# A change to a kernel

A Trainium2 kernel in raw Bass. Each change is traced through the code before it is run; then its result is given, and at the end why.

## The inputs

From the reference program:

~~~python
kernel_name = 'mk_prb_d2_jaxref_r8_67abf5'
~~~

The reference program's inputs, by name, type and shape:

~~~text
L0_attn_x_q: float32 [16, 256, 128]
L0_attn_w_q: float32 [16, 64, 128]
L0_attn_w_k: float32 [16, 64, 128]
L0_attn_w_v: float32 [16, 64, 128]
L0_attn_w_o: float32 [1024, 128]
L0_ffn_router_w: float32 [8, 128]
L0_ffn_w_gate: float32 [8, 128, 512]
L0_ffn_w_up: float32 [8, 128, 512]
L0_ffn_w_down: float32 [8, 512, 128]
L1_attn_Wq: float32 [128, 128]
L1_attn_Wk: float32 [128, 128]
L1_attn_Wv: float32 [256, 128]
L1_attn_Wg: float32 [256, 128]
L1_attn_Wo: float32 [128, 256]
L1_attn_gnorm_w: float32 [64]
L1_ffn_Wqkv: float32 [6, 128, 3072]
L1_ffn_q_scale: float32 [6, 64]
L1_ffn_k_scale: float32 [6, 64]
L1_ffn_Wo: float32 [6, 1024, 128]
L1_ffn_ln_g: float32 [6, 128]
L1_ffn_ln_b: float32 [6, 128]
L1_ffn_W1: float32 [6, 128, 682]
L1_ffn_b1: float32 [6, 682]
L1_ffn_W2: float32 [6, 341, 128]
L1_ffn_b2: float32 [6, 128]
~~~

## The kernel

This version passes the check below. Parts that the changes do not touch are left out, as marked.

~~~python
from contextlib import ExitStack
import numpy as np
import concourse.bass as bass
from concourse import mybir
F32 = mybir.dt.float32
BF16 = mybir.dt.bfloat16
ACT = mybir.ActivationFunctionType
ALU = mybir.AluOpType
AX = mybir.AxisListType
P = 128
SEQS, TOKENS, D = 16, 256, 128
BLOCKS = SEQS * TOKENS // P
BPS = TOKENS // P
LN_EPS = 1e-5
MASKED = -1e30
LN_EXP = "natural_log_exp_and_others"
CONSTS = {}
_at = 0
for _name, _n in (("ident", P), ("causal", 3 * P), ("rank", 256), ("ret_cos", 512), ("ret_sin", 512),
                  ("ret_decay", 4 * 3 * P), ("rotary", 512), ("band", 512), ("band_prev", 512)):
    CONSTS[_name] = (_at, _n)
    _at += _n
N_CONST = _at
def const_tables():
# ... lines 25 to 31 left out
    parts["rank"] = np.tile(8.0 - np.arange(8), (P, 32))
# ... lines 33 to 36 left out
class Memory:
    def __init__(self, nc, stack, phase):
        self.nc, self.stack, self.phase = nc, stack, phase
    def sb(self, name, shape, dt=F32):
        return self.stack.enter_context(self.nc.sbuf_tensor(f"{self.phase}_{name}", shape, dt))
    def banks(self):
        return [self.stack.enter_context(self.nc.psum_tensor(f"{self.phase}_bank{i}", [P, 512], F32)) for i in range(8)]
    def sem(self, name):
        return self.stack.enter_context(self.nc.semaphore(f"{self.phase}_{name}"))
# ... lines 46 to 62 left out
        def _(sp):
            if x_dram is not None:
                x_view = x_dram.rearrange("s (b p) f -> p (s b) f", p=P)
                for g in range(groups):
                    ks = slice(g * per, (g + 1) * per)
                    sp.dma_start(x1[:, ks, :], x_view[:, ks, :]).then_inc(x_in[g], 16)
                sp.dma_start(const[:, :], const_dram).then_inc(const_in, 16)
        @block.gpsimd
        def _(pool):
            if x_dram is not None:
                pool.memset(eps[:, :], LN_EPS).then_inc(eps_done, 1)
# ... lines 74 to 97 left out
        def _(pe):
            if x_dram is not None:
                pe.wait_ge(const_in, 16)
            ident = const[:, slice_of("ident")]
            for k in range(BLOCKS):
                pe.wait_ge(xn_done, k + 1)
                last = nc.tensor.transpose(bank[k // 4][:, k % 4 * P:(k % 4 + 1) * P], xn[:, k, :], ident)
                if k % 4 == 3:
                    last.then_inc(turned, 1)
        @block.scalar
        def _(act):
            if x_dram is not None:
                act.wait_ge(eps_done, 1)
            for g in range(groups):
                act.wait_ge(mv_done, g + 1)
                nc.scalar.activation(std[:, g * per:(g + 1) * per], mv[:, g * per:(g + 1) * per, 1],
                                     ACT.Sqrt, bias=eps[:, 0:1]).then_inc(std_done, 1)
            for q in range(8):
                act.wait_ge(turned, q + 1)
                nc.scalar.activation(xn_t[:, q * 512:(q + 1) * 512], bank[q][:, :], ACT.Copy).then_inc(copied, 1)
def slice_of(name):
    at, n = CONSTS[name]
    return slice(at, at + n)
A_HEADS, A_DIM = 16, 64
A_CHUNKS = A_HEADS // 2
A_WIDE = A_HEADS * A_DIM
def causal_attention(nc, wq_dram, wk_dram, wv_dram, wo_dram, x1, xn_t, ident_f, ident_b, causal_b,
                     for_later):
    with ExitStack() as stack:
# ... lines 127 to 151 left out
        H, C = A_HEADS, A_CHUNKS
        @block.sync
        def _(sp):
            for w, dram in ((wq, wq_dram), (wk, wk_dram), (wv, wv_dram)):
                sp.dma_start(w[:, :], dram).then_inc(w_in, 16)
            sp.dma_start(wo[:, :, :], wo_dram.rearrange("(c p) f -> p c f", p=P)).then_inc(w_in, 16)
            for i, (tile, dram) in enumerate(for_later):
                sp.dma_start(tile, dram).then_inc(later_in, 16)
            sp.wait_ge(later_in, 16 * len(for_later))
        @block.gpsimd
        def _(pool):
            nc.gpsimd.memset(q_even[A_DIM:P, :, :], 0.0).then_inc(zeros_done, 1)
            pool.wait_ge(zeros_done, 1)
            nc.gpsimd.memset(q_odd[0:A_DIM, :, :], 0.0).then_inc(zeros_done, 1)
            pool.wait_ge(zeros_done, 2)
            nc.gpsimd.tensor_copy(xs[:, :], xn_t[:, 0:TOKENS]).then_inc(xs_ready, 1)
            with pool.Fori(1, SEQS) as s:
                pool.wait_ge(v_psum, s * 4)
                nc.gpsimd.tensor_copy(xs[:, :], xn_t[:, bass.ds(s * TOKENS, TOKENS)]).then_inc(xs_ready, 1)
        @block.tensor
        def _(pe):
            def project_qk(n, c, first=False):
                if c >= 2:
                    pe.wait_ge(qk_act if c % 2 == 0 else qk_dve, n * (C // 2) + c // 2)
                elif not first:
                    pe.wait_ge(v_act if c % 2 == 0 else v_dve, n * 2)
                    pe.wait_ge(added, n * BPS)
                for i, w in enumerate((wq, wk)):
                    last = nc.tensor.matmul(proj_bank[c % 2][:, i * TOKENS:(i + 1) * TOKENS],
                                            w[:, c * P:(c + 1) * P], xs[:, :], start=True, stop=True)
                last.then_inc(qk_psum, 1)
            def project_v(n, u):
                if u < 2:
                    pe.wait_ge(qk_act if u == 0 else qk_dve, (n + 1) * (C // 2))
                else:
                    pe.wait_ge(v_act if u % 2 == 0 else v_dve, n * 2 + u // 2)
                last = nc.tensor.matmul(proj_bank[u % 2][:, :], xs[:, u // 2 * P:(u // 2 + 1) * P],
                                        wv[:, u % 2 * 512:(u % 2 + 1) * 512], start=True, stop=True)
                last.then_inc(v_psum, 1)
            def job(s, ahead):
                for t in range(H + 3):
                    if t < H:
                        c = t // 2
                        if t % 2 == 0:
                            pe.wait_ge(qk_act if c % 2 == 0 else qk_dve, s * (C // 2) + c // 2 + 1)
                        pe.wait_ge(exp_done, s * H + t)
                        sc, q = score_bank[t % 2], (q_even, q_odd)[t % 2]
# ... lines 199 to 250 left out
        def copy_qk(copy, c, done):
            src = proj_bank[c % 2]
            copy(q_even[0:A_DIM, c, :], src[0:A_DIM, 0:TOKENS], A_DIM ** -0.5)
            copy(q_odd[A_DIM:P, c, :], src[A_DIM:P, 0:TOKENS], A_DIM ** -0.5)
            copy(k_t[:, c, :], src[:, TOKENS:2 * TOKENS], 1.0).then_inc(done, 1)
        @block.scalar
        def _(act):
            def copy(out, src, scale):
                return nc.scalar.activation(out, src, ACT.Copy, scale=scale)
# ... lines 260 to 282 left out
            def copy_v(n):
                for u in (0, 2):
                    act.wait_ge(v_psum, n * 4 + u + 1)
                    nc.scalar.activation(v[:, u // 2, 0:512], proj_bank[0][:, :], ACT.Copy).then_inc(v_act, 1)
# ... lines 287 to 297 left out
            def copy(out, src, scale):
                return nc.vector.tensor_scalar(out, src, scale, None, ALU.mult)
# ... lines 300 to 331 left out
            def copy_v(n):
                for u in (1, 3):
                    dve.wait_ge(v_psum, n * 4 + u + 1)
                    nc.vector.tensor_copy(v[:, u // 2, 512:1024], proj_bank[1][:, :]).then_inc(v_dve, 1)
# ... lines 336 to 344 left out
EXPERTS, D_FF = 8, 512
FC = D_FF // P
def mixture_of_experts(nc, router_dram, x1, xn_t, const, wg, wu, wd):
    NB, E = BLOCKS, EXPERTS
    TC = 4
    CHUNKS = NB // TC
    with ExitStack() as stack:
# ... lines 352 to 365 left out
        ROUTE_STEPS = 16
        @block.sync
        def _(sp):
            sp.dma_start(rw[:, :], router_dram).then_inc(rw_in, 16)
        @block.gpsimd
        def _(pool):
            nc.gpsimd.tensor_copy(xs[:, :], xn_t[:, 0:TC * P]).then_inc(xs_ready, 1)
            with pool.Fori(1, CHUNKS) as n:
                pool.wait_ge(up_psum, n * E * FC)
                nc.gpsimd.tensor_copy(xs[:, :], xn_t[:, bass.ds(n * (TC * P), TC * P)]).then_inc(xs_ready, 1)
        @block.tensor
        def _(pe):
            def down(n, e):
                pe.wait_ge(hid_done, (n * E + e + 1) * FC)
                pe.wait_ge(added, (n * E + e - 1) * TC + 2 * TC)
                for b in range(TC):
                    for c in range(FC):
                        last = nc.tensor.matmul(down_bank[e % 2][:, b * P:(b + 1) * P], hid[:, e % 2, c, b * P:(b + 1) * P],
                                                wd[:, e, c, :], start=c == 0, stop=c == FC - 1)
                last.then_inc(down_psum, 1)
# ... lines 386 to 406 left out
        def _(act):
            act.wait_ge(route, 2)
            nc.scalar.activation(small["expo"][:, :, :], small["below"][:, :, :], ACT.Exp).then_inc(expo_done, 1)
            act.sem_inc(gate_done, 2)
            with act.Fori(0, CHUNKS) as n:
                for i in range(E * FC):
                    act.wait_ge(gate_psum, n * (E * FC) + i + 1)
                    if i >= 2:
                        act.wait_ge(hid_done, n * (E * FC) + i - 1)
                    nc.scalar.activation(gate[:, i % 2, :], gate_bank[i % 2][:, :], ACT.Silu).then_inc(gate_done, 1)
# ... lines 417 to 419 left out
            def over_experts(t):
                return t[:, :].unsqueeze(2).broadcast_to([P, NB, E])
# ... lines 422 to 457 left out
            def add_expert(n, e):
                dve.wait_ge(down_psum, n * E + e + 1)
                dve.wait_ge(added, (n * E + e) * TC + TC)
                for b in range(TC):
                    dst = x1[:, bass.ds(n * TC + b, 1), :].rearrange("p o f -> p (o f)")
                    w = s["weight"][:, bass.ds(n * TC + b, 1), e]
                    v.scalar_tensor_tensor(dst, down_bank[e % 2][:, b * P:(b + 1) * P], w, dst, ALU.mult, ALU.add).then_inc(added, 1)
# ... lines 465 to 477 left out
R_HEADS, R_DK, R_DV = 4, 32, 64
# ... lines 479 to 497 left out
def retention(nc, wqkv_dram, wg_dram, wo_dram, gnorm_dram, x1, xn_t, const, eps):
    V_WIDE = R_HEADS * R_DV
    with ExitStack() as stack:
# ... lines 501 to 534 left out
        NBH = BPS * R_HEADS
        @block.sync
        def _(sp):
            sp.dma_start(wqkv[:, :], wqkv_dram).then_inc(w_in, 16)
            sp.dma_start(wg[:, :], wg_dram).then_inc(w_in, 16)
            sp.dma_start(wo[:, :, :], wo_dram.rearrange("(c p) f -> p c f", p=P)).then_inc(w_in, 16)
            sp.dma_start(gnorm[:, :], gnorm_dram.partition_broadcast(P)).then_inc(w_in, 16)
        @block.gpsimd
        def _(pool):
            nc.gpsimd.memset(q_t[:, :, :], 0.0).then_inc(zeroed, 1)
            cos = const[:, slice_of("ret_cos")].rearrange("p (b n) -> p b n", b=BPS)
            def job(s):
                pool.wait_ge(qkv_psum, s * BPS + 1)
                nc.gpsimd.tensor_copy(xs[:, :], xn_t[:, bass.ds(s * TOKENS, TOKENS)]).then_inc(xs_ready, 1)
                pool.wait_ge(raw_ready, BPS * (s + 1))
                nc.gpsimd.tensor_tensor(part1[:, :, :], raw[:, :, :], cos, ALU.mult).then_inc(part1_done, 1)
            with pool.Fori(0, SEQS) as s:
                job(s)
# ... lines 553 to 634 left out
            def halves(t, which):
                return t.rearrange("p b (n two d) -> p two (b n) d", two=2, d=hd)[:, which]
# ... lines 637 to 666 left out
LAYERS, HEADS, DIM, WINDOW = 6, 16, 64, 32
PAIRS = HEADS // 2
HIDDEN = 341
H_ROWS = (128, 128, 85)
QK_SCALE = 8.0
VEC = {"ln_g": 0, "ln_b": 1, "b2": 2, "b_a": 3, "b_gate": 6}
N_VEC = 9
# ... lines 674 to 686 left out
def band_masks():
    i, j = np.arange(P)[:, None], np.arange(P)[None, :]
    own = np.where((j <= i) & (i - j <= WINDOW), 0.0, MASKED)
    before = np.where(i <= j[:, 0:WINDOW], 0.0, MASKED)
    return {"band": np.tile(own, (1, 4)), "band_prev": np.tile(before, (1, HEADS))}
def transformer(nc, t, y_t, const, ident_f, ident_b, eps):
    with ExitStack() as stack:
# ... lines 694 to 728 left out
        S = {n: m.sem(n) for n in (
# ... lines 730 to 738 left out
        K = 8
        def jobs(eng, body, ffn_alone, layer_start):
            with eng.Fori(0, LAYERS) as layer:
                layer_start(layer)
                body(layer, 0, layer * SEQS, False, True)
                with eng.Fori(1, SEQS - 1) as s:
                    body(layer, s, layer * SEQS + s, True, True)
                body(layer, SEQS - 1, layer * SEQS + SEQS - 1, True, False)
                ffn_alone(layer * SEQS + SEQS - 1)
        def plain_wait(eng):
            eng.wait_ge(S["zeroed"], 7)
        def units_of(slot, J):
            return 8 * J + 5 + slot, 1 if slot < 3 or slot == 7 else 0, (slot + 1) % 4
        def has_unit(slot, has_next):
            return 0 <= slot < (K if has_next else 3)
        def first_unit(u, J):
            return 8 * J + u, u // 4, u % 4
        def y_tokens(s, start, n):
            return y_t[:, bass.ds(s * TOKENS + start, n)]
# ... lines 758 to 776 left out
        def _(pool):
# ... lines 778 to 790 left out
            g.memset(ln_q[:, 1:2], float(8 * np.log(2.0))).then_inc(S["zeroed"], 1)
            pool.wait_ge(S["zeroed"], 7)
            h = D // 2
            def carry_wait():
                g.tensor_tensor(carrier[0:h, :], ones[0:h, 0:1], ones[0:h, 0:1], ALU.mult)
            def products_written(pairs, extra=0):
                pool.wait_ge(S["part1_done"], 2 * pairs + extra)
                pool.wait_ge(S["k_scaled"], pairs)
            def load_xs(s, J, b):
                pool.wait_ge(S["v_psum"], 4 * J + 2 * b + 1)
                carry_wait()
                g.tensor_copy(xs[0:h, b, :], y_t[0:h, bass.ds(s * TOKENS + b * P, P)]).then_inc(S["xs_ready"], 1)
                if b == 0:
                    g.tensor_copy(xs[h:D, 0, 1:P], y_t[h:D, bass.ds(s * TOKENS, P - 1)]).then_inc(S["xs_ready"], 1)
                else:
                    g.tensor_copy(xs[h:D, 1, :], y_t[h:D, bass.ds(s * TOKENS + P - 1, P)]).then_inc(S["xs_ready"], 1)
                pool.wait_ge(S["xs_ready"], 4 * J + 2 * b + 2)
            def unit(U, b, u):
                kind = u % 2
                pool.wait_ge(S["raw_ready"], U + 1)
                pool.wait_ge(S["rot_done"], U + 1)
                src = raw[:, u % 2, :].rearrange("p (n d) -> p n d", d=DIM)
                cos = table[:, b, 2 * kind, :].unsqueeze(1).broadcast_to([P, 8, DIM])
                g.tensor_tensor(part1[:, u % 2, :].rearrange("p (n d) -> p n d", d=DIM), src, cos, ALU.mult).then_inc(S["part1_done"], 1)
            def scale_k(U, b, u):
                pool.wait_ge(S["rot_done"], U + 3)
                pool.wait_ge(S["inv_norm_done"], U + 1)
                r = rot[:, u, :].rearrange("p (n d) -> p n d", d=DIM)
                g.tensor_tensor(r, r, norm2[:, b, u, :].unsqueeze(2).broadcast_to([P, 8, DIM]), ALU.mult).then_inc(S["k_scaled"], 1)
            def load_xf(s, J):
                pool.wait_ge(S["centred_done"], J + 1)
                pool.wait_ge(S["y_added"], J + 1)
                carry_wait()
                g.tensor_copy(xf[0:h, :], y_t[0:h, bass.ds(s * TOKENS, TOKENS)]).then_inc(S["xf_ready"], 1)
                g.tensor_copy(xf[h:D, 1:TOKENS], y_t[h:D, bass.ds(s * TOKENS, TOKENS - 1)]).then_inc(S["xf_ready"], 1)
                pool.wait_ge(S["xf_ready"], 2 * J + 2)
            def body(layer, s, J, has_ffn, has_next):
                for slot in range(K + 1):
                    if slot == 1 and has_ffn:
                        products_written(4 * J + 2, 2)
                        load_xf(s - 1, J - 1)
                    if slot == 2 and has_next:
                        products_written(4 * J + 3, 1)
                        load_xs(s + 1, J + 1, 0)
                    if has_unit(slot, has_next):
                        unit(*units_of(slot, J))
                    if slot % 2 and has_unit(slot - 1, has_next):
                        scale_k(*units_of(slot - 1, J))
                    if slot == 4 and has_next:
                        products_written(4 * J + 4, 2)
                        load_xs(s + 1, J + 1, 1)
            def layer_start(layer):
                J = layer * SEQS
                pool.wait_ge(S["ffn_added"], J + 1)
                load_xs(0, J, 0)
                load_xs(0, J, 1)
                pool.wait_ge(S["table_done"], layer + 2)
                for u in range(5):
                    unit(*first_unit(u, J))
                    if u in (2, 4):
                        scale_k(*first_unit(u - 1, J))
            def ffn_alone(F):
                products_written(4 * F + 4)
                load_xf(SEQS - 1, F)
            jobs(pool, body, ffn_alone, layer_start)
        @block.tensor
        def _(pe):
            mm = nc.tensor.matmul
            def unit_project(U, b, u, first=False):
                if not first:
                    pe.wait_ge(S["raw_ready"], U)
                half = u // 2
                at = (u % 2) * HEADS * DIM + half * 512
                mm(unit_bank[:, :], xs[:, b, :], wqkv[:, at:at + 512], start=True, stop=True).then_inc(S["unit_psum"], 1)
            def unit_turn(U, b, u, J_unit):
                if u % 2:
                    pe.wait_ge(S["k_scaled"], 4 * J_unit + 2 * b + u // 2 + 1)
                else:
                    pe.wait_ge(S["rot_done"], U + 3)
                if u % 2:
                    pe.wait_ge(S["q_even_sb"], 4 * J_unit + 2 * b + u // 2 + 2)
                    pe.wait_ge(S["q_odd_sb"], 4 * J_unit + 2 * b + u // 2 + 2)
                else:
                    pe.wait_ge(S["k_sb"], 4 * J_unit + 2 * b + u // 2 + 1)
                for i in range(4):
                    last = nc.tensor.transpose(q_turn_bank[:, i * P:(i + 1) * P], rot[:, u, i * P:(i + 1) * P], ident_f)
                last.then_inc(S["unit_turned"], 1)
            def v_project(J, u):
                b, half = u // 2, u % 2
                if u:
                    pe.wait_ge(S["v_sb"], 4 * J + u)
                at = 2 * HEADS * DIM + half * 512
                mm(v_bank[:, :], xs[:, b, :], wqkv[:, at:at + 512], start=True, stop=True).then_inc(S["v_psum"], 1)
            def scores(J, k):
                b, g4 = k // 4, k % 4
                if k % 2 == 0:
                    n = 4 * J + 2 * b + g4 // 2 + 1 + 1
                    pe.wait_ge(S["q_even_sb"], n)
                    pe.wait_ge(S["q_odd_sb"], n)
                    pe.wait_ge(S["k_sb"], n)
                pe.wait_ge(S["exp_done"], K * J + k - 1 + 2)
                sc = score_bank[k % 2]
                mm(sc[:, :], ident_b[:, :], band_b[:, :], start=True, stop=False)
                for i in range(4):
                    h = 4 * g4 + i
                    q = (q_even, q_odd)[h % 2]
                    tok = slice(b * P, (b + 1) * P)
                    last = mm(sc[:, i * P:(i + 1) * P], q[:, h // 2, tok], k_t[:, h // 2, tok], start=False, stop=i == 3)
                last.then_inc(S["scores_psum"], 1)
            def scores_before(J, has_ffn):
                for name in ("q_even_sb", "q_odd_sb"):
                    pe.wait_ge(S[name], 4 * J + 2 + 2 + 1)
                if has_ffn:
                    pe.wait_ge(S["ln_var_done"], J)
                else:
                    pe.wait_ge(S["ffn_added"], J + 1)
                mm(misc_bank[0:WINDOW, :], ident_b[:, 0:WINDOW], prev_b[:, :], start=True, stop=False)
                for h in range(HEADS):
                    q = (q_even, q_odd)[h % 2]
                    last = mm(misc_bank[0:WINDOW, h * WINDOW:(h + 1) * WINDOW], q[:, h // 2, P:P + WINDOW],
                              k_t[:, h // 2, P - WINDOW:P], start=False, stop=h == HEADS - 1)
                last.then_inc(S["prev_psum"], 1)
            def turn_probs(J, k):
                pe.wait_ge(S["probs_ready"], K * J + k + 1)
                pe.wait_ge(S["turned_sb"], K * J + k + 1)
                for i in range(4):
                    last = nc.tensor.transpose(p_turn_bank[:, i * P:(i + 1) * P], probs[:, k % 4, i, :], ident_f)
                last.then_inc(S["turned"], 1)
            def outputs(J, k):
                b, g4 = k // 4, k % 4
                if k % 2 == 0:
                    pe.wait_ge(S["o_sb"], 4 * J + k // 2 + 1)
                    pe.wait_ge(S["v_sb"], 4 * J + 2 * b + (k % 4) // 2 + 1)
                pe.wait_ge(S["turned_sb"], K * J + k + 2)
                if b:
                    pe.wait_ge(S["prev_turned"], 4 * J + k - 4 + 1)
                for i in range(4):
                    h = 4 * g4 + i
                    rows = slice(h % 2 * DIM, (h % 2 + 1) * DIM)
                    at = (h // 2 % 4) * P
                    hd = slice(h * DIM, (h + 1) * DIM)
                    last = mm(out_bank[rows, at:at + P], v[:, b, hd], probs_t[:, k % 2, i * P:(i + 1) * P], start=True, stop=b == 0)
                    if b:
                        last = mm(out_bank[rows, at:at + WINDOW], v[P - WINDOW:P, 0, hd],
                                  probs_prev_t[P - WINDOW:P, g4, i * WINDOW:(i + 1) * WINDOW], start=False, stop=True)
                last.then_inc(S["out_psum"], 1)
            def project_out(J):
                pe.wait_ge(S["o_sb"], 4 * J + 4 + 1)
                pe.wait_ge(S["ffn_added"], J + 1)
                for c in range(PAIRS):
                    last = mm(misc_bank[:, 0:TOKENS], wo[:, c, :], o_t[:, c, :], start=c == 0, stop=c == PAIRS - 1)
                last.then_inc(S["wo_psum"], 1)
            def ffn_mean(F):
                pe.wait_ge(S["xf_ready"], 2 * F + 2)
                mm(misc_bank[:, 0:TOKENS], ones[:, :], xf[:, :], start=True, stop=True).then_inc(S["mean_psum"], 1)
            def ffn_var(F):
                pe.wait_ge(S["sq_f_done"], F + 1)
                mm(misc_bank[:, 0:TOKENS], ones[:, :], sq_f[:, :], start=True, stop=True).then_inc(S["var_psum"], 1)
            def ffn_w1(F, c):
                rows = H_ROWS[c]
                if c == 0:
                    pe.wait_ge(S["xn_f_done"], F + 1)
                if c == 2:
                    pe.wait_ge(S["hid_done"], 3 * F + 1)
                for i in range(2):
                    at = i * HIDDEN + c * P
                    last = mm(w1_bank[c][0:rows, i * TOKENS:(i + 1) * TOKENS], w1[:, at:at + rows], xn_f[:, :], start=True, stop=True)
                last.then_inc(S["w1_psum"], 1)
            def ffn_w2(F):
                pe.wait_ge(S["hid_done"], 3 * F + 3)
                for c, rows in enumerate(H_ROWS):
                    last = mm(misc_bank[:, 0:TOKENS], w2[0:rows, c, :], hid[0:rows, c, :], start=c == 0, stop=c == 2)
                last.then_inc(S["w2_psum"], 1)
            def next_unit(k, J):
                if k in (3, 7):
                    pe.wait_ge(S["xs_ready"], 4 * J + (6 if k == 3 else 8))
                unit_project(*units_of(k, J))
            def body(layer, s, J, has_ffn, has_next):
                next_unit(0, J)
                for k in range(K + 3):
                    if k < K:
                        scores(J, k)
                    if k == 4:
                        scores_before(J, has_ffn)
                    if 2 <= k < K + 2:
                        turn_probs(J, k - 2)
                    if k == 3 and has_ffn:
                        ffn_var(J - 1)
                    if k < 4:
                        v_project(J, k)
                    if has_unit(k - 2, has_next):
                        U, b, u = units_of(k - 2, J)
                        unit_turn(U, b, u, J if k - 2 < 3 else J + 1)
                    if k == 0 and has_ffn:
                        project_out(J - 1)
                    if k == K and has_ffn:
                        pe.wait_ge(S["raw_ready"], 8 * J + (13 if has_next else 8))
                        ffn_w1(J - 1, 1)
                    if k == K + 2 and has_ffn:
                        ffn_w2(J - 1)
                    if k >= 3:
                        outputs(J, k - 3)
                    if k == K + 1 and has_ffn:
                        ffn_w1(J - 1, 2)
                    if has_unit(k + 1, has_next):
                        next_unit(k + 1, J)
                    if k == K - 1 and has_ffn:
                        pe.wait_ge(S["v_sb"], 4 * J + 4)
                        ffn_w1(J - 1, 0)
                    if k == 1 and has_ffn:
                        ffn_mean(J - 1)
            def layer_start(layer):
                J = layer * SEQS
                pe.wait_ge(S["wqkv_in"], 16 * (layer + 1))
                pe.wait_ge(S["xs_ready"], 4 * J + 4)
                for u in range(7):
                    if u < 5:
                        unit_project(*first_unit(u, J), first=u == 0)
                    if u >= 2:
                        unit_turn(*first_unit(u - 2, J), J)
                plain_wait(pe)
                pe.wait_ge(S["wo_in"], 16 * (layer + 1))
                pe.wait_ge(S["ffn_in"], 16 * 5 * (layer + 1))
            def ffn_alone(F):
                project_out(F)
                ffn_mean(F)
                ffn_var(F)
                for c in range(3):
                    ffn_w1(F, c)
                ffn_w2(F)
                plain_wait(pe)
                pe.wait_ge(S["ffn_added"], F + 2)
            pe.sem_inc(S["v_psum"], 3)
            pe.sem_inc(S["wo_psum"], 1)
            pe.wait_ge(S["const_done"], 2)
            pe.wait_ge(S["zeroed"], 7)
            jobs(pe, body, ffn_alone, layer_start)
        @block.scalar
        def _(act):
            a = nc.scalar.activation
            def unit_copy(U, b, u):
                act.wait_ge(S["unit_psum"], U + 1)
                act.wait_ge(S["rot_done"], U + 1)
                a(raw[:, u % 2, :], unit_bank[:, :], ACT.Copy)
                a(sq[:, u % 2, :], unit_bank[:, :], ACT.Square).then_inc(S["raw_ready"], 1)
            def unit_norm(U, b, u):
                act.wait_ge(S["norm2_done"], 2 * U + 2)
                a(ln_n[:, u % 2, :], norm2[:, b, u, :], ACT.Ln, scale=2.0 ** 16).then_inc(S["ln_n_done"], 1)
                act.wait_ge(S["ln_n_done"], U + 1)
                a(norm2[:, b, u, :], ln_n[:, u % 2, :], ACT.Exp, scale=-0.5, bias=ln_q[:, u % 2:u % 2 + 1]).then_inc(S["inv_norm_done"], 1)
            def unit_out(U, b, u):
                act.wait_ge(S["unit_turned"], U + 1 + 4)
                src = q_turn_bank[:, :].rearrange("p (c t) -> p c t", t=P)
                pairs, tok = slice(u // 2 * 4, u // 2 * 4 + 4), slice(b * P, (b + 1) * P)
                if u % 2:
                    a(k_t[:, pairs, tok], src, ACT.Copy).then_inc(S["k_sb"], 1)
                else:
                    a(q_even[0:DIM, pairs, tok], src[0:DIM], ACT.Copy).then_inc(S["q_even_sb"], 1)
            def v_copy(J, u):
                act.wait_ge(S["v_psum"], 4 * J + u + 1 + 3)
                b, half = u // 2, u % 2
                a(v[:, b, half * 512:(half + 1) * 512], v_bank[:, :], ACT.Copy).then_inc(S["v_sb"], 1)
            def exps(J, k):
                b, g4 = k // 4, k % 4
                act.wait_ge(S["neg_top_done"], K * J + k + 1)
                for i in range(4):
                    h = 4 * g4 + i
                    last = a(probs[:, k % 4, i, :], score_bank[k % 2][:, i * P:(i + 1) * P], ACT.Exp,
                             scale=norm2[:, b, h // 8 * 2, h % 8:h % 8 + 1], bias=neg_top[:, k, i:i + 1],
                             accum_out=sums[:, k, i:i + 1])
                last.then_inc(S["exp_done"], 1)
                if b:
                    act.wait_ge(S["arg_ready"], 4 * J + g4 + 1)
                    a(probs_prev[:, g4, :, :], arg_prev[:, g4, :, :], ACT.Exp).then_inc(S["exp_prev_done"], 1)
            def turned_copy(J, k):
                act.wait_ge(S["turned"], K * J + k + 1)
                a(probs_t[:, k % 2, :], p_turn_bank[:, :], ACT.Copy).then_inc(S["turned_sb"], 1)
            def ffn_square(F):
                act.wait_ge(S["centred_done"], F + 2)
                a(sq_f[:, :], centred[:, :], ACT.Square).then_inc(S["sq_f_done"], 1)
            def ffn_rstd(F):
                act.wait_ge(S["var_psum"], F + 1)
                a(ln_var[:, :], misc_bank[:, 0:TOKENS], ACT.Ln, bias=eps[:, 0:1]).then_inc(S["ln_var_done"], 1)
                act.wait_ge(S["ln_var_done"], F + 1)
                a(rstd_f[:, :], ln_var[:, :], ACT.Exp, scale=-0.5).then_inc(S["rstd_f_done"], 1)
            def ffn_gelu(F, c):
                rows = H_ROWS[c]
                act.wait_ge(S["w1_psum"], 3 * F + c + 1)
                a(gelu[0:rows, c, :], w1_bank[c][0:rows, TOKENS:2 * TOKENS], ACT.Gelu,
                  bias=vec[0:rows, VEC["b_gate"] + c:VEC["b_gate"] + c + 1]).then_inc(S["gelu_done"], 1)
            def body(layer, s, J, has_ffn, has_next):
                for k in range(K + 2):
                    if has_unit(k, has_next):
                        unit_copy(*units_of(k, J))
                    if k >= 2:
                        turned_copy(J, k - 2)
                    if has_unit(k - 1, has_next):
                        unit_norm(*units_of(k - 1, J))
                    if k < K:
                        exps(J, k)
                    if k < 4:
                        v_copy(J, k)
                    if k == 2 and has_ffn:
                        ffn_square(J - 1)
                    if k == 3 and has_ffn:
                        ffn_rstd(J - 1)
                    if has_unit(k - 2, has_next):
                        unit_out(*units_of(k - 2, J))
                    if k == K and has_ffn:
                        ffn_gelu(J - 1, 0)
                        ffn_gelu(J - 1, 1)
                    if k == K + 1 and has_ffn:
                        ffn_gelu(J - 1, 2)
                        nc.scalar.preload_act_table_set(LN_EXP)
            def layer_start(layer):
                J = layer * SEQS
                for u in range(7):
                    if u < 5:
                        unit_copy(*first_unit(u, J))
                    if 1 <= u <= 5:
                        unit_norm(*first_unit(u - 1, J))
                    if u >= 2:
                        unit_out(*first_unit(u - 2, J))
            def ffn_alone(F):
                ffn_square(F)
                ffn_rstd(F)
                for c in range(3):
                    ffn_gelu(F, c)
                nc.scalar.preload_act_table_set(LN_EXP)
            nc.scalar.preload_act_table_set(LN_EXP)
            act.sem_inc(S["exp_done"], 2)
            act.sem_inc(S["turned_sb"], 1)
            act.sem_inc(S["k_sb"], 1)
            act.sem_inc(S["q_even_sb"], 1)
            act.wait_ge(S["zeroed"], 7)
            jobs(act, body, ffn_alone, layer_start)
        @block.vector
        def _(dve):
            w = nc.vector
            hd = DIM // 2
            def unit_rotate(U, b, u):
                kind, slot = u % 2, u % 2
                dve.wait_ge(S["raw_ready"], U + 1)
                w.tensor_reduce(norm2[:, b, u, :], sq[:, slot, :].rearrange("p (n d) -> p n d", d=DIM), AX.X, ALU.add
                                ).then_inc(S["norm2_done"], 1)
                src = raw[:, slot, :].rearrange("p (n two d) -> p two n d", two=2, d=hd)
                dst = part2[:, slot, :].rearrange("p (n two d) -> p two n d", two=2, d=hd)
                for o in range(2):
                    sin = table[:, b, 2 * kind + 1, o * hd:(o + 1) * hd].unsqueeze(1).broadcast_to([P, 8, hd])
                    last = w.tensor_tensor(dst[:, o], src[:, 1 - o], sin, ALU.mult)
                last.then_inc(S["part2_done"], 1)
                dve.wait_ge(S["norm2_done"], 2 * U + 1)
                w.tensor_scalar(norm2[:, b, u, :], norm2[:, b, u, :], 1e-24, None, ALU.max).then_inc(S["norm2_done"], 1)
                dve.wait_ge(S["part2_done"], U + 1)
                dve.wait_ge(S["part1_done"], U + 1)
                dve.wait_ge(S["unit_turned"], U + 1)
                w.tensor_tensor(rot[:, u, :], part1[:, slot, :], part2[:, slot, :], ALU.add).then_inc(S["rot_done"], 1)
            def unit_out(U, b, u):
                if u % 2 == 0:
                    dve.wait_ge(S["unit_turned"], U + 1 + 4)
                    src = q_turn_bank[:, :].rearrange("p (c t) -> p c t", t=P)
                    w.tensor_copy(q_odd[DIM:P, u // 2 * 4:u // 2 * 4 + 4, b * P:(b + 1) * P], src[DIM:P]).then_inc(S["q_odd_sb"], 1)
            def maxima(J, k):
                b, g4 = k // 4, k % 4
                dve.wait_ge(S["scores_psum"], K * J + k + 1)
                last = w.tensor_reduce(top[:, k, :], score_bank[k % 2][:, :].rearrange("p (n j) -> p n j", j=P), AX.X, ALU.max)
                if b:
                    dve.wait_ge(S["prev_psum"], J + 1)
                    before = misc_bank[0:WINDOW, g4 * P:(g4 + 1) * P].rearrange("p (n j) -> p n j", j=WINDOW)
                    last = w.tensor_reduce(top_prev[:, g4, :], before, AX.X, ALU.max)
                last.then_inc(S["top_done"], 1)
                dve.wait_ge(S["top_done"], K * J + k + 1)
                if b:
                    w.tensor_tensor(top[0:WINDOW, k, :], top[0:WINDOW, k, :], top_prev[:, g4, :], ALU.max).then_inc(S["top_joined"], 1)
                    dve.wait_ge(S["top_joined"], 4 * J + g4 + 1)
                inv_q = norm2[:, b, g4 // 2 * 2, g4 % 2 * 4:g4 % 2 * 4 + 4]
                w.scalar_tensor_tensor(neg_top[:, k, :], top[:, k, :], -1.0, inv_q, ALU.mult, ALU.mult).then_inc(S["neg_top_done"], 1)
                if b:
                    w.tensor_tensor(arg_prev[:, g4, :, :], before, inv_q[0:WINDOW].unsqueeze(2).broadcast_to([WINDOW, 4, WINDOW]),
                                    ALU.mult).then_inc(S["arg_scaled"], 1)
                    dve.wait_ge(S["arg_scaled"], 4 * J + g4 + 1 + 1)
                    dve.wait_ge(S["neg_top_done"], K * J + k + 1)
                    w.tensor_tensor(arg_prev[:, g4, :, :], arg_prev[:, g4, :, :],
                                    neg_top[0:WINDOW, k, :].unsqueeze(2).broadcast_to([WINDOW, 4, WINDOW]), ALU.add).then_inc(S["arg_ready"], 1)
            def normalise_probs(J, k):
                b, g4 = k // 4, k % 4
                dve.wait_ge(S["exp_done"], K * J + k + 1 + 2)
                if b:
                    dve.wait_ge(S["exp_prev_done"], 4 * J + g4 + 1)
                    w.tensor_reduce(sum_prev[:, g4, :], probs_prev[:, g4, :, :], AX.X, ALU.add).then_inc(S["sum_prev_done"], 1)
                    dve.wait_ge(S["sum_prev_done"], 4 * J + g4 + 1)
                    w.tensor_tensor(sums[0:WINDOW, k, :], sums[0:WINDOW, k, :], sum_prev[:, g4, :], ALU.add).then_inc(S["sums_joined"], 1)
                    dve.wait_ge(S["sums_joined"], 4 * J + g4 + 1)
                w.reciprocal(inv[:, k, :], sums[:, k, :]).then_inc(S["inv_done"], 1)
                dve.wait_ge(S["inv_done"], K * J + k + 1)
                w.tensor_tensor(probs[:, k % 4, :, :], probs[:, k % 4, :, :], inv[:, k, :].unsqueeze(2).broadcast_to([P, 4, P]),
                                ALU.mult).then_inc(S["probs_ready"], 1)
                if b:
                    w.tensor_tensor(probs_prev[:, g4, :, :], probs_prev[:, g4, :, :],
                                    inv[0:WINDOW, k, :].unsqueeze(2).broadcast_to([WINDOW, 4, WINDOW]), ALU.mult).then_inc(S["prev_normed"], 1)
                    dve.wait_ge(S["prev_normed"], 4 * J + g4 + 1)
                    w.transpose(probs_prev_t[P - WINDOW:P, g4, :], probs_prev[:, g4, :, :].rearrange("p n j -> p (n j)")).then_inc(S["prev_turned"], 1)
            def out_copy(J, f):
                dve.wait_ge(S["out_psum"], K * J + 2 * f + 2)
                b, half = f // 2, f % 2
                w.tensor_copy(o_t[:, 4 * half:4 * half + 4, b * P:(b + 1) * P], out_bank[:, :].rearrange("p (c t) -> p c t", t=P)
                              ).then_inc(S["o_sb"], 1)
            def residual(s, J):
                dve.wait_ge(S["wo_psum"], J + 2)
                dst = y_tokens(s, 0, TOKENS)
                w.tensor_tensor(dst, misc_bank[:, 0:TOKENS], dst, ALU.add).then_inc(S["y_added"], 1)
            def ffn_centre(F):
                dve.wait_ge(S["mean_psum"], F + 1)
                w.tensor_tensor(centred[:, :], xf[:, :], misc_bank[:, 0:TOKENS], ALU.subtract).then_inc(S["centred_done"], 1)
            def ffn_norm(F):
                dve.wait_ge(S["rstd_f_done"], F + 1)
                w.scalar_tensor_tensor(scaled[:, :], centred[:, :], vec[:, VEC["ln_g"]:VEC["ln_g"] + 1], rstd_f[:, :],
                                       ALU.mult, ALU.mult).then_inc(S["scaled_done"], 1)
                dve.wait_ge(S["scaled_done"], F + 1)
                w.tensor_scalar(xn_f[:, :], scaled[:, :], vec[:, VEC["ln_b"]:VEC["ln_b"] + 1], None, ALU.add).then_inc(S["xn_f_done"], 1)
            def ffn_hidden(F, c):
                rows = H_ROWS[c]
                dve.wait_ge(S["gelu_done"], 3 * F + c + 1)
                w.scalar_tensor_tensor(hid[0:rows, c, :], w1_bank[c][0:rows, 0:TOKENS], vec[0:rows, VEC["b_a"] + c:VEC["b_a"] + c + 1],
                                       gelu[0:rows, c, :], ALU.add, ALU.mult).then_inc(S["hid_done"], 1)
            def ffn_add(s, F):
                dve.wait_ge(S["w2_psum"], F + 1)
                dst = y_tokens(s, 0, TOKENS)
                w.scalar_tensor_tensor(dst, misc_bank[:, 0:TOKENS], vec[:, VEC["b2"]:VEC["b2"] + 1], dst, ALU.add, ALU.add
                                       ).then_inc(S["ffn_added"], 1)
            def body(layer, s, J, has_ffn, has_next):
                for k in range(K + 3):
                    if k < K:
                        maxima(J, k)
                    if 1 <= k <= K:
                        normalise_probs(J, k - 1)
                    if k == 0 and has_ffn:
                        residual(s - 1, J - 1)
                    if k == 2 and has_ffn:
                        ffn_centre(J - 1)
                    if has_unit(k, has_next):
                        unit_rotate(*units_of(k, J))
                    if has_unit(k - 2, has_next):
                        unit_out(*units_of(k - 2, J))
                    if k == 4 and has_ffn:
                        ffn_norm(J - 1)
                    if k == K and has_ffn:
                        ffn_hidden(J - 1, 0)
                        ffn_hidden(J - 1, 1)
                    if k == K + 1 and has_ffn:
                        ffn_hidden(J - 1, 2)
                    if k == K + 2 and has_ffn:
                        ffn_add(s - 1, J - 1)
                    if k >= 4 and k % 2 == 0:
                        out_copy(J, (k - 4) // 2)
            def layer_start(layer):
                J = layer * SEQS
                dve.wait_ge(S["scales_in"], 16 * (layer + 1))
                for b in range(BPS):
                    base = const[:, slice_of("rotary")].rearrange("p (b n) -> p b n", b=BPS)[:, b, :]
                    last = w.tensor_tensor(table[:, b, :, :].rearrange("p a d -> p (a d)"), base, qk_scales[:, :], ALU.mult)
                last.then_inc(S["table_done"], 1)
                dve.wait_ge(S["table_done"], layer + 2)
                for u in range(7):
                    if u < 5:
                        unit_rotate(*first_unit(u, J))
                    if u >= 2:
                        unit_out(*first_unit(u - 2, J))
                dve.wait_ge(S["ffn_in"], 16 * 5 * (layer + 1))
            def ffn_alone(F):
                residual(SEQS - 1, F)
                ffn_centre(F)
                ffn_norm(F)
                for c in range(3):
                    ffn_hidden(F, c)
                ffn_add(SEQS - 1, F)
            w.tensor_copy(band_b[:, :], const[:, slice_of("band")]).then_inc(S["const_done"], 1)
            w.tensor_copy(prev_b[:, :], const[:, slice_of("band_prev")]).then_inc(S["const_done"], 1)
            for name, n in (("rot_done", 2), ("unit_turned", 4), ("q_odd_sb", 1), ("o_sb", 1), ("table_done", 1),
                            ("ffn_added", 1), ("centred_done", 1), ("arg_scaled", 1)):
                dve.sem_inc(S[name], n)
            dve.wait_ge(S["zeroed"], 7)
            jobs(dve, body, ffn_alone, layer_start)
def add_transposed(nc, x1, y_t, ident):
    with ExitStack() as stack:
        m = Memory(nc, stack, "last")
        bank = m.banks()
        turned, added = m.sem("turned"), m.sem("added")
        block = stack.enter_context(nc.Block())
        @block.tensor
        def _(pe):
            for k in range(BLOCKS):
                last = nc.tensor.transpose(bank[k // 4][:, k % 4 * P:(k % 4 + 1) * P], y_t[:, k * P:(k + 1) * P], ident)
                if k % 4 == 3:
                    last.then_inc(turned, 1)
        @block.vector
        def _(dve):
            for q in range(8):
                dve.wait_ge(turned, q + 1)
                dst = x1[:, 4 * q:4 * q + 4, :]
                nc.vector.tensor_tensor(dst, bank[q][:, :].rearrange("p (k f) -> p k f", f=D), dst, ALU.add).then_inc(added, 1)
def store_output(nc, x1, out_dram):
    with ExitStack() as stack:
        m = Memory(nc, stack, "store")
        stored = m.sem("stored")
        block = stack.enter_context(nc.Block())
        view = out_dram.rearrange("s (b p) f -> p (s b) f", p=P)
        @block.sync
        def _(sp):
            sp.dma_start(view, x1[:, :, :]).then_inc(stored, 16)
            sp.wait_ge(stored, 16)
def program(nc, t, out):
    with ExitStack() as stack:
        m = Memory(nc, stack, "main")
        x1 = m.sb("x1", [P, BLOCKS, D])
        xn_t = m.sb("xn_t", [P, SEQS * TOKENS])
        const = m.sb("const", [P, N_CONST])
        eps = m.sb("eps", [P, 1])
        ident_b = m.sb("ident_b", [P, P], BF16)
        ident_f = const[:, slice_of("ident")]
        with ExitStack() as first_layer:
            f = Memory(nc, first_layer, "layer0")
            causal_b = f.sb("causal_b", [P, 3 * P], BF16)
            wg, wu = (f.sb(n, [P, EXPERTS, D_FF]) for n in ("wg", "wu"))
            wd = f.sb("wd", [P, EXPERTS, FC, D])
            normalise(nc, "norm0", x1, xn_t, const, eps, t["x"], t["const"], ((ident_b, "ident"), (causal_b, "causal")))
            causal_attention(nc, t["wq"], t["wk"], t["wv"], t["wo"], x1, xn_t, ident_f, ident_b, causal_b,
                             ((wg[:, :, :], t["moe_gate"].rearrange("e p n -> p e n")), (wu[:, :, :], t["moe_up"].rearrange("e p n -> p e n")),
                              (wd[:, :, :, :], t["moe_down"].rearrange("e (c p) n -> p e c n", p=P))))
            mixture_of_experts(nc, t["router"], x1, xn_t, const, wg, wu, wd)
        normalise(nc, "norm1", x1, xn_t, const, eps)
        retention(nc, t["ret_qkv"], t["ret_g"], t["ret_o"], t["ret_gnorm"], x1, xn_t, const, eps)
        transformer(nc, t, xn_t, const, ident_f, ident_b, eps)
        add_transposed(nc, x1, xn_t, ident_f)
        store_output(nc, x1, out)
def kernel(**inputs):
    import concourse.bacc as bacc
    from concourse.bass_utils import run_bass_kernel_spmd
    a = {n: np.asarray(v) for n, v in inputs.items()}
    def proj(w):
        return w.reshape(-1, D).T
    b1 = np.zeros((LAYERS, 2, 3 * P), np.float32)
    b1[:, :, 0:HIDDEN] = a["L1_ffn_b1"].reshape(LAYERS, 2, HIDDEN)
    vectors = np.concatenate([a["L1_ffn_ln_g"][:, None], a["L1_ffn_ln_b"][:, None], a["L1_ffn_b2"][:, None],
                              b1.reshape(LAYERS, 6, P)], 1).transpose(0, 2, 1)
    scales = np.concatenate([f(a[n]) for n in ("L1_ffn_q_scale", "L1_ffn_k_scale")
                             for f in (lambda w: w, lambda w: np.roll(w, DIM // 2, 1))], 1)
    arrays = {
        "tr_qkv": a["L1_ffn_Wqkv"], "tr_o": a["L1_ffn_Wo"], "tr_w1": a["L1_ffn_W1"], "tr_w2": a["L1_ffn_W2"],
        "tr_vec": vectors, "tr_scales": scales,
        "x": a["L0_attn_x_q"],
        "const": const_tables(),
        "router": a["L0_ffn_router_w"].T, "moe_gate": a["L0_ffn_w_gate"], "moe_up": a["L0_ffn_w_up"], "moe_down": a["L0_ffn_w_down"],
        "ret_qkv": np.concatenate([a["L1_attn_Wq"].T, a["L1_attn_Wk"].T, a["L1_attn_Wv"].T], 1),
        "ret_g": a["L1_attn_Wg"].T, "ret_o": a["L1_attn_Wo"].T, "ret_gnorm": a["L1_attn_gnorm_w"],
        "wq": proj(a["L0_attn_w_q"]), "wk": proj(a["L0_attn_w_k"]), "wv": proj(a["L0_attn_w_v"]), "wo": a["L0_attn_w_o"],
    }
    arrays = {"in_" + n: np.ascontiguousarray(v) for n, v in arrays.items()}
    nc = bacc.Bacc("TRN2", target_bir_lowering=False, num_devices=1)
    t = {n[3:]: nc.dram_tensor(n, list(v.shape), F32, kind="ExternalInput").ap() for n, v in arrays.items()}
    out = nc.dram_tensor("result", [SEQS, TOKENS, D], F32, kind="ExternalOutput").ap()
    program(nc, t, out)
    r = run_bass_kernel_spmd(nc, [arrays], core_ids=[0])
    return r.results[0]["result"]
~~~

## The check

Each version is built for the chip and then run in the instruction-level simulator with its race detector on. The run must end, and the outputs must be finite and agree with the reference within bounds. A version can fail by a data race, a semaphore race, a deadlock, NaN or inf, wrong values, a read of memory that it has not written, or a refusal by the build. The simulator fills memory that was never written with NaN and refuses most reads of bytes that still belong to an earlier tile. The race detector takes semaphore waits and drains, with what follows from them, as order. Queue order serves between TensorE's matmuls and transposes, except in the row-tile case below; on another engine it does not order a compute instruction's write after an earlier compute instruction's read, whatever the distance. It also counts as data races, when nothing orders them, two engines on one PSUM bank and 32-partition quadrant, reads included; two matmuls from different row tiles of one tiling mode into one bank and quadrant; and two Pool instructions in which different Q7 cores both read or both write the same 16 partitions, the cores being counted from each operand's start partition. A wait on an engine's compute instruction covers its earlier compute instructions. Most reads of SBUF or PSUM bytes last written under another tensor's name are refused, padding included.

## Change 1, to the kernel above

~~~diff
--- before.py
+++ after.py
@@ -978,9 +978,6 @@
                         ffn_var(J - 1)
                     if k < 4:
                         v_project(J, k)
-                    if has_unit(k - 2, has_next):
-                        U, b, u = units_of(k - 2, J)
-                        unit_turn(U, b, u, J if k - 2 < 3 else J + 1)
                     if k == 0 and has_ffn:
                         project_out(J - 1)
                     if k == K and has_ffn:
@@ -994,6 +991,9 @@
                         ffn_w1(J - 1, 2)
                     if has_unit(k + 1, has_next):
                         next_unit(k + 1, J)
+                    if has_unit(k - 2, has_next):
+                        U, b, u = units_of(k - 2, J)
+                        unit_turn(U, b, u, J if k - 2 < 3 else J + 1)
                     if k == K - 1 and has_ffn:
                         pe.wait_ge(S["v_sb"], 4 * J + 4)
                         ffn_w1(J - 1, 0)
@@ -1079,10 +1079,12 @@
                 a(gelu[0:rows, c, :], w1_bank[c][0:rows, TOKENS:2 * TOKENS], ACT.Gelu,
                   bias=vec[0:rows, VEC["b_gate"] + c:VEC["b_gate"] + c + 1]).then_inc(S["gelu_done"], 1)
             def body(layer, s, J, has_ffn, has_next):
-                for k in range(K + 2):
+                for k in range(K + 3):
                     if has_unit(k, has_next):
                         unit_copy(*units_of(k, J))
-                    if k >= 2:
+                    if has_unit(k - 3, has_next):
+                        unit_out(*units_of(k - 3, J))
+                    if 2 <= k < K + 2:
                         turned_copy(J, k - 2)
                     if has_unit(k - 1, has_next):
                         unit_norm(*units_of(k - 1, J))
@@ -1094,8 +1096,6 @@
                         ffn_square(J - 1)
                     if k == 3 and has_ffn:
                         ffn_rstd(J - 1)
-                    if has_unit(k - 2, has_next):
-                        unit_out(*units_of(k - 2, J))
                     if k == K and has_ffn:
                         ffn_gelu(J - 1, 0)
                         ffn_gelu(J - 1, 1)
@@ -1220,6 +1220,8 @@
                                        ).then_inc(S["ffn_added"], 1)
             def body(layer, s, J, has_ffn, has_next):
                 for k in range(K + 3):
+                    if has_unit(k - 3, has_next):
+                        unit_out(*units_of(k - 3, J))
                     if k < K:
                         maxima(J, k)
                     if 1 <= k <= K:
@@ -1230,8 +1232,6 @@
                         ffn_centre(J - 1)
                     if has_unit(k, has_next):
                         unit_rotate(*units_of(k, J))
-                    if has_unit(k - 2, has_next):
-                        unit_out(*units_of(k - 2, J))
                     if k == 4 and has_ffn:
                         ffn_norm(J - 1)
                     if k == K and has_ffn:
~~~

### Trace

1. Hunks, in order.
   - PE `body`: `unit_turn` of slot k-2 moves behind `project_out`, `ffn_w1(J - 1, 1)`, `ffn_w2`, `outputs`, `ffn_w1(J - 1, 2)` and `next_unit(k + 1)`. It touches `rot`, `q_turn_bank`, `unit_turned`.
   - ACT `body`: the trip count becomes K + 3 = 11, `unit_out(k - 3)` sits before `turned_copy`, and `turned_copy` is bounded by K + 2. It touches `q_even`, `k_t`, `q_even_sb`, `k_sb`.
   - ACT: the old `unit_out(k - 2)` goes.
   - DVE: `unit_out(k - 3)` heads the trip and the old one goes. It touches `q_odd`, `q_odd_sb`.

2. Are all units still turned and copied? With `has_next`, slots 0..7 turn on PE trips 2..9 and are copied on trips 3..10. ACT now has trip 10 and DVE already had it. Without `has_next`, slots 0..2 turn on 2..4 and are copied on 3..5. `turned_copy` runs for k = 2..9, eight as before. No increment is lost.

3. Does `scores` wait for a copy that comes too late? At k=4, n = 4J+4. The seed of 1 plus three k units means slot 0, copied at the start of ACT trip 3. At k=6, n = 4J+5 needs q slot 1 (trip 4) and k slot 2 (ACT trip 5), which follows its turn on PE trip 4. Both come from PE turns issued before the waiting score.

4. `scores_before` at k=4 wants `4 * J + 2 + 2 + 1` = 4J+5 on both q counters, so slot 1. Its turn ends PE trip 3; ACT and DVE copy at the head of trip 4. Would either need PE trip 4 first? ACT precedes it with `unit_copy` of slot 4, whose matmul PE issued on trip 3, and `exps(J, 3)`. `turned_copy(2)`, which does need later PE work, comes after `unit_out`. DVE does it before `maxima(J, 4)`. No cycle; had ACT kept `turned_copy` ahead, this would have closed one.

5. Chain between turns: slot 0 (u=1) waits `k_scaled` 4J+3 and q counters 4J+4, met by slot 7 of the previous body, copied on its trip 10. Slot 1 (u=2) waits `k_sb` 4J+4, slot 0, ACT trip 3. Slot 2 waits q counters 4J+5, trip 4. Slot 5 on PE trip 7 waits slot 4's `k_sb`, ACT trip 7, before any wait on PE trip 8.

6. `next_unit(3)` now precedes turn 0. It waits `xs_ready` 4J+6 from Pool slot 2, which needs `part1_done` 8J+7, `k_scaled` 4J+3 and `v_psum` from PE trip 1. None depends on turn 0. `next_unit(7)` needs Pool slot 4 and v projections through trip 3. `unit_rotate` of slot j needs `unit_turned` U+1, the turn of slot j-4 on PE trip j-2, so also free.

7. Tail: PE trip 8 waits raw 8J+13 (ACT trip 7), `ffn_w1` 1, `outputs(5)`, turn 6. PE trip 9 waits `hid_done` 3F+1 before turn 7. DVE gives it on trip 8, after copying slot 5 (turned on PE trip 7) and after gelu 0 on ACT trip 8. `outputs(6)` needs `o_sb` 4J+4, DVE trip 8. Turn 7 then lets trip 10 on ACT and DVE proceed. PE trip 10 needs gelu 2 and hidden 2, both on trip 9.

8. Bank collisions on `q_turn_bank`: for even u, ACT reads partitions 0-63 and DVE 64-127, different quadrants, which the Trainium skill's PSUM page lets run together. For odd u only ACT reads. PE overwrites only after `k_sb`, or both q counters, for the previous unit. The aliasing of `w1_bank` is in left-out lines; its c=2 wait on `hid_done` 3F+1 and c=0 wait on `v_sb` are unchanged, and nothing printed ties it to `q_turn_bank`.

9. Write after read on `q_even`, `q_odd`, `k_t`: copying slot 3 (next b=0) waits its turn on PE trip 5, behind scores 0..3 and `scores_before`. Slot 7 (b=1) waits a turn behind scores 7. The `unit_turned` wait covers earlier PE instructions. `rot` is rewritten only after `unit_turned`. `norm2`, `raw` and `part2` are guarded by `raw_ready` and `rot_done`, untouched; `probs_t` by `turned`.

10. ACT trip 10 runs Copy after `preload_act_table_set(LN_EXP)`. The ScalarE page of the Trainium skill lists copy in every set, so the result is right.

11. Layer edges: the last body copies everything by trip 5, so `layer_start` meets `k_sb` 4J+1 and its own loops are unchanged.

12. Nothing fails. The riskiest point is `scores_before` on trip 4 against the delayed q copies; placing `unit_out` ahead of `turned_copy` and `maxima` closes it. Forecast: the version passes.

Verdict before the run: it passes the check (chance of passing: 93 in 100).

### Result

The version passed the check.

## Why change 1 passed

A near version deadlocked:

~~~text
DeadlockException: Deadlock detected!
simulate(): machine quiescent with 8 timeline(s) still parked — deadlock:
  Core 0: PE waits for DVE, DVE waits for PE.
  The program has branches, so an instruction said to be still to come may never run.
  Core 0: PE is stuck at I-4083 (RegisterAlu, just before kernel.py:907): tr_q_odd_sb (Sem205) is 4 and must be >= 5. DVE I-5899 (TensorCopy, kernel.py:1152) adds 1 on each pass of its loop, and DVE is stuck in that loop at I-6034; 11 more instructions would add to it.
[cut]
~~~

From that version to this one:

~~~diff
--- before.py
+++ after.py
@@ -1221,4 +1221,6 @@
             def body(layer, s, J, has_ffn, has_next):
                 for k in range(K + 3):
+                    if has_unit(k - 3, has_next):
+                        unit_out(*units_of(k - 3, J))
                     if k < K:
                         maxima(J, k)
@@ -1229,6 +1231,4 @@
                     if k == 2 and has_ffn:
                         ffn_centre(J - 1)
-                    if has_unit(k - 3, has_next):
-                        unit_out(*units_of(k - 3, J))
                     if has_unit(k, has_next):
                         unit_rotate(*units_of(k, J))
~~~

The tightest place is the first trip that handles block 1. On trip 4 PE runs `scores_before`, which needs both q counters at `4 * J + 2 + 2 + 1`, so 5 at J = 0. The seed and three first q units give 4. The fifth increment is the copy of slot 1, which PE turns on trip 3 and which ACT and DVE now copy on trip 4.

DVE's `maxima(J, 4)` has `b` = 1 and waits `dve.wait_ge(S["prev_psum"], J + 1)`, which only the last matmul of `scores_before` raises. DVE must therefore issue `unit_out` of slot 1 before `maxima`. The two lines at the head of its trip do that.

The near version copied slot 1 after `maxima` and `normalise_probs`. Its message fits: PE stands with `tr_q_odd_sb` at 4 where 5 is needed, the TensorCopy I-5899 would add 1, and DVE is stuck at I-6034 in that same loop. That I-6034 is the `prev_psum` wait is likely; the message does not name it.

The deciding rule comes from the code: each engine issues in program order, so an increment placed behind a wait that depends on it never comes. ACT keeps the same rule by placing `unit_out` before `turned_copy(J, 2)`, whose transpose PE issues after `scores_before`; the opposite ACT order is not run.

On a chip. No chip run of this version is shown, and a pass in the simulator leaves that open.

The trace in hindsight. The forecast was right. Step 4 decided it: it followed `scores_before` to slot 1 and found both copies ahead of the waits that need later PE work. It spelled out the ACT cycle; for DVE it only stated the order before `maxima(J, 4)`, without quoting the `prev_psum` wait that the near version met.

The recounts agree: q counters 4J+5 for `scores_before`, `k_sb` 4J+4 for slot 1, `xs_ready` 4J+6 for `next_unit(3)`, raw 8J+13, `o_sb` 4J+4.

Step 8 left the aliasing of `w1_bank` open, since those lines are not printed. The pass settles it for the checker only.

To carry over. When a PSUM copy is moved one trip later in a software pipeline, find the first consumer on another engine that counts it, and check that the copying engine issues the copy before any wait which that consumer must satisfy.
